# A change to a kernel

A Trainium2 kernel in raw Bass. Each change is traced through the code before it is run; then its result is given, and at the end why.

## The inputs

From the reference program:

~~~python
kernel_name = 'mk_adaln_d1_jaxref_r8_ed8d82'
~~~

The reference program's inputs, by name, type and shape:

~~~text
L0_attn_x: float32 [1, 1024, 256]
L0_attn_Wq: float32 [256, 256]
L0_attn_bq: float32 [256]
L0_attn_Wk: float32 [256, 256]
L0_attn_bk: float32 [256]
L0_attn_Wv: float32 [256, 256]
L0_attn_bv: float32 [256]
L0_attn_Wo: float32 [256, 256]
L0_attn_bo: float32 [256]
L0_attn_slopes: float32 [16]
L0_ffn_router_w: float32 [16, 256]
L0_ffn_expert_bias: float32 [16]
L0_ffn_gate_proj: float32 [16, 256, 224]
L0_ffn_up_proj: float32 [16, 256, 224]
L0_ffn_down_proj: float32 [16, 224, 256]
L0_c: float32 [1, 256]
L0_wmod: float32 [256, 1536]
~~~

## The kernel

This version passes the check below. Parts that the changes do not touch are left out, as marked.

~~~python
from contextlib import ExitStack
import numpy as np
import concourse.bass as bass
from concourse import mybir
F32 = mybir.dt.float32
BF16 = mybir.dt.bfloat16
U32 = mybir.dt.uint32
I32 = mybir.dt.int32
ALU = mybir.AluOpType
ACT = mybir.ActivationFunctionType
AX_X = mybir.AxisListType.X
P = 128
T = 1024
NT = T // P
E = 256
KE = E // P
H = 16
D = E // H
VW = D + 1
CH = 512
NCH = T // CH
TC = CH // P
LN_EPS = 1e-5
GATE_MIN = 0.25
HT = P // D
Q_PARTS = (0, 1, 2, 0, 1, 0)
K_PARTS = (0, 0, 0, 1, 1, 2)
R_QK = 6 * D
R_AL = 6 * TC
R_M = 3
R_ALL = R_QK + R_AL + R_M
W_DIST = T + (NT - 1) * P
DIST0 = (NT - 1) * P
SLOTS = 4
NX = 16
TOPK = 4
INTER = 224
IH = INTER // 2
NTAB = 48
MAX_TILES = (T * TOPK + NX * (P - 1)) // P
def host_constants():
    def bf16_bits(a):
        return (np.ascontiguousarray(a, np.float32).view(np.uint32) >> 16).astype(np.uint16)
    i = np.arange(P)[:, None]
    dist = -np.abs(i - (np.arange(W_DIST)[None, :] - DIST0)).astype(np.float32)
    c = (np.arange(P) % NT)[:, None]
    j = np.arange(T)[None, :]
# ... lines 48 to 57 left out
    return {
        "ident": np.eye(P, dtype=np.float32),
        "dist": dist,
        "alibi_key": alibi_key,
        "alibi_sign": alibi_sign,
# ... lines 63 to 65 left out
        "route": np.concatenate([merge] + [np.broadcast_to(r, (P, r.shape[-1])) for r in (
            np.arange(NX), P * np.arange(NT), np.arange(NTAB), np.arange(P),
            1 + T * np.arange(TOPK)[None, None, :] + P * np.arange(NT)[None, :, None] + np.arange(P)[:, None, None])
            for r in [np.asarray(r).reshape(-1 if np.ndim(r) == 1 else P, *([] if np.ndim(r) == 1 else [-1]))]],
            1).astype(np.float32),
    }
def on_partitions(ap, n):
    return bass.AP(ap.tensor, ap.offset, [[0, n]] + [list(a) for a in ap.ap])
def adaln_block(nc, a, out):
    with ExitStack() as ctx:
        def sb(name, shape, dt=F32):
            return ctx.enter_context(nc.sbuf_tensor(name, shape, dt))
        def sem(name):
            return ctx.enter_context(nc.semaphore(name))
        def dram(name, shape, dt):
            return nc.dram_tensor(name, shape, dt, kind="Internal").ap()
# ... lines 82 to 91 left out
        def carver(flat):
            used = [0]
            def carve(shape, dt=F32):
                n = int(np.prod(shape[1:])) * (1 if dt in (F32, U32, I32) else 2) // (1 if dt in (F32, U32, I32) else 4)
                v = flat[0:shape[0], used[0]:used[0] + n]
                used[0] += n
                assert used[0] <= flat.shape[1]
                v = v if dt == F32 else v.bitcast(dt)
                names = "abcdef"[:len(shape) - 1]
                return v.rearrange(f"p ({' '.join(names)}) -> p {' '.join(names)}",
                                   **{c: m for c, m in zip(names[1:], shape[2:])}) if len(shape) > 2 else v
            return carve
        early = carver(flat_gu)
# ... lines 105 to 130 left out
        rwT = sb("rwT", [P, KE, NX])
        slopes = sb("slopes", [P, H])
        slope_hc = sb("slope_hc", [P, 1])
        ident = sb("ident", [P, P])
        triangle = sb("triangle", [P, 2, P], BF16)
        route = sb("route", [P, NCH * VW + NX + NT + NTAB + P + NT * TOPK])
        merge = route[:, 0:NCH * VW]
        dist = sb("dist", [P, W_DIST])
        table_call = sb("table_call", [1, 1])
        stats = sb("stats", [P, NT, 6])
# ... lines 141 to 148 left out
        v_st = sb("v_st", [P, 2, NT, 32])
        bias_t = sb("bias_t", [P, 2, W_DIST])
        bias_d = sb("bias_d", [P, SLOTS, P])
        slope_now = sb("slope_now", [P, 2, 1])
        junk = sb("junk", [P, 2, CH], BF16)
        mx = sb("mx", [P, 2, NT, NCH])
# ... lines 155 to 164 left out
        xn = v_all
        late = carver(bias_t[:].rearrange("p s n -> p (s n)"))
        attT = late([P, 2, KE, P])
        logits = late([P, NT, NX])
# ... lines 169 to 177 left out
        before = late([P, NT, NX])
# ... lines 179 to 209 left out
        ps = ctx.enter_context(nc.psum_tensor("ps", [P, 8, CH], F32))
# ... lines 211 to 220 left out
        consts_in = sem("consts_in")
        dist_in = sem("dist_in")
        al_in = sem("al_in")
        sign_in = sem("sign_in")
        slopes_in = sem("slopes_in")
        router_in = sem("router_in")
        rows_in = sem("rows_in")
# ... lines 228 to 234 left out
        act_evac = sem("act_evac")
        mod_done = sem("mod_done")
        dve_chain = sem("dve_chain")
        q_bias_done = sem("q_bias_done")
        preload = sem("preload")
        sign_done = sem("sign_done")
        pool_chain = sem("pool_chain")
        raw_mod = sem("raw_mod")
        qk_first = sem("qk_first")
        qk_rest = sem("qk_rest")
        qk_second = sem("qk_second")
        qk_split = sem("qk_split")
        qk_stored = [sem(f"qk_stored{n}") for n in range(3)]
        al_done = sem("al_done")
        al_stored = sem("al_stored")
        v_done = sem("v_done")
        st_in = [sem(f"st_in{s}") for s in range(SLOTS)]
        al_ld = [sem(f"al_ld{s}") for s in range(SLOTS)]
        v_init = sem("v_init")
        slope_cp = sem("slope_cp")
        bias_t_done = sem("bias_t_done")
        bias_d_done = sem("bias_d_done")
        v_staged = sem("v_staged")
        max_ready = sem("max_ready")
        max_used = sem("max_used")
        negm_done = sem("negm_done")
        mT_ready = sem("mT_ready")
        m_chain = sem("m_chain")
        m_evac = sem("m_evac")
        m_stored = sem("m_stored")
        m_in = sem("m_in")
        st_ready = sem("st_ready")
        exp_done = sem("exp_done")
        pv_done = sem("pv_done")
        o_evac = sem("o_evac")
        ot_ready = sem("ot_ready")
        ot_recip = sem("ot_recip")
        ot_used = sem("ot_used")
        settled = sem("settled")
        fin = sem("fin")
        late_in = sem("late_in")
        wo_done = sem("wo_done")
        xg_done = sem("xg_done")
# ... lines 278 to 317 left out
        N_GROUPS = 23
        emptied_by = (["dve"] * 3 + ["act", "dve"] * 2 + ["act"] * 16)
        bank_of = [0, 1, 2, 3, 4, 5, 6, 7, 2, 3, 4, 5, 6, 2, 3, 4, 5, 6, 2, 3, 4, 5, 6]
        def count(group, engine):
            return sum(e == engine for e in emptied_by[:group + 1])
        def wait_emptied(eng, group):
            s = dve_evac if emptied_by[group] == "dve" else act_evac
            eng.wait_ge(s, count(group, emptied_by[group]))
        def settle(eng):
            eng.sem_inc(settled, 1)
        def at(i, c, per=SLOTS, k=1):
            return k * (4 * i + c)
        def is0(i):
            return isinstance(i, int) and i == 0
        def steps(eng, step):
            for c in (-2, -1, 0):
                step(0, c)
            with eng.Fori(0, 3) as i:
                for c in range(1, 1 + SLOTS):
                    step(i, c)
            for c in (1, 2, 3):
                step(3, c)
        def tiles(eng, tile, first, last):
            for k in range(first, 8):
                tile(0, k)
            with eng.Fori(2, MAX_TILES // 4) as i:
                for c in range(4):
                    tile(i, c)
            for k in range(MAX_TILES // 4 * 4, last):
                tile(MAX_TILES // 4, k - MAX_TILES // 4 * 4)
        def kind(i, c):
            if isinstance(i, int):
                h = 4 * i + c
                return h + 2 < H, 0 <= h + 1 < H, h >= 0, h >= 1
            return True, True, True, True
        @block.sync
        def _(sp):
# ... lines 355 to 359 left out
            def load_w(n):
                w = a[("Wq", "Wk", "Wv", "Wo")[n]]
                sp.dma_start(w_raw[:, n], w.rearrange("(k p) e -> p k e", p=P)).then_inc(w_in[n], 16)
# ... lines 363 to 365 left out
            sp.dma_start(wmod[:, :, 2 * E:], wm[:, :, 2 * E:]).then_inc(wmod_in[1], 16)
            sp.dma_start(dist[:], a["dist"]).then_inc(dist_in, 16)
            load_w(2)
            load_w(3)
# ... lines 370 to 373 left out
            def store_qk(n):
                f, first, last = ((0, 0, 2), (0, 2, HT), (1, 0, HT))[n]
                p0, p1 = D * first, D * last
                for w, rows in enumerate((q_rows, k_rows)):
                    sp.wait_ge(qk_split, 4 * f + 2 * w + 2)
                    g = 0
                    for k in (3, 2, 1):
                        src = (qk_part[p0:p1, w, f, 0:k, :] if w == 0 else
                               qk_part[p0:p1, w, f, 3 - k:4 - k, :].broadcast_to([p1 - p0, k, T]))
                        sp.dma_start(rows[g:g + k, P * f + p0:P * f + p1, :].rearrange("g r t -> r g t"),
                                     src).then_inc(qk_stored[n], 16)
                        g += k
            def load_qk(i, c):
                s, h = c % SLOTS, at(i, c)
                sp.dma_start(q_st[0:R_QK, s, :], q_rows[:, bass.ds(h * D, D), :]).then_inc(st_in[s], 16)
                for ch in range(NCH):
                    sp.dma_start(k_st[0:R_QK, ch, s, :], k_rows[:, bass.ds(h * D, D), :]).then_inc(st_in[s], 16)
            def load_al(i, c):
                s, h = c % SLOTS, at(i, c)
                for ch in range(NCH):
                    sp.dma_start(k_st[R_QK:R_QK + R_AL, ch, s, :], al_rows[:, bass.ds(h * NT + ch * TC, TC), :]).then_inc(al_ld[s], 16)
            store_qk(0)
            sp.wait_ge(qk_stored[0], 16 * 6)
# ... lines 397 to 406 left out
            def step(i, c):
                _, rows, _, _ = kind(i, c)
                if not isinstance(i, int) or 2 <= 4 * i + c + 3 < H:
                    if not isinstance(i, int) or 4 * i + c >= 1:
                        sp.wait_ge(st_ready, at(i, c, k=NT))
                    load_qk(i, c + 3)
                    load_al(i, c + 3)
                if rows:
                    g = c + 1
                    sp.wait_ge(m_evac, at(i, g) + 1)
                    sp.dma_start(m_rows[at(i, g)].rearrange("r i x -> (r i) x"), m_row[:]).then_inc(m_stored, 16)
                    sp.wait_ge(m_stored, at(i, g, k=16) + 16)
                    sp.dma_start(q_st[R_QK + R_AL:R_ALL, g % SLOTS, :],
                                 m_rows[at(i, g)].rearrange("r i x -> r (i x)")).then_inc(m_in, 16)
                if is0(i) and c == 0:
                    store_qk(2)
                    sp.wait_ge(qk_stored[2], 16 * 6)
# ... lines 424 to 440 left out
        def _(act):
# ... lines 442 to 451 left out
            for ch in range(NCH):
                g = XT + KE * ch
                act.wait_ge(pe_group, g + 1)
                act.activation(hT[:, 0, CH * ch:CH * ch + CH], ps[:, bank_of[g], :], ACT.Identity,
                               bias=modc[:, 0, 0:1], scale=modc[:, 1, 0:1]).then_inc(act_evac, 1)
            def evac_qk(n, g, w, f, ch):
                act.wait_ge(pe_group, g + 1)
                if n >= 2:
                    act.wait_ge(qk_rest, n - 1)
                bias = q_bias_s[:, f:f + 1] if w == 0 else qk_bias[:, 1, f:f + 1]
                act.activation(qk_f[:, n % 2], ps[:, bank_of[g], :], ACT.Identity, bias=bias,
                               scale=D ** -0.5 if w == 0 else 1.0).then_inc(act_evac, 1)
                act.wait_ge(act_evac, count(g, "act"))
                act.copy(qk_part[:, w, f, 0, CH * ch:CH * ch + CH], qk_f[:, n % 2]).then_inc(qk_first, 1)
            def second_part(n, w, f, ch):
                act.wait_ge(qk_rest, n + 1)
                act.copy(qk_part[:, w, f, 1, CH * ch:CH * ch + CH], qk_r[:, n % 2]).then_inc(qk_second, 1)
            def make_bias_t(i, c, third):
                if not (isinstance(i, int) and 4 * i + c < 2):
                    act.wait_ge(max_used, at(i, c - 1, k=16))
                settle(act)
                w = W_DIST // 3
                act.activation(bias_t[:, c % 2, w * third:w * third + w], dist[:, w * third:w * third + w], ACT.Identity,
                               scale=slopes[:, bass.ds(at(i, c), 1)]).then_inc(bias_t_done, 1)
            act.wait_ge(consts_in, 16 * 4)
            act.wait_ge(q_bias_done, 1)
            for n in range(4):
                evac_qk(n, Q0 + n, n // 2, 0, n % 2)
            act.wait_ge(dist_in, 16)
            act.wait_ge(slopes_in, 16)
            for h in range(2):
                for third in range(3):
                    make_bias_t(0, h, third)
            act.activation(table_call[:], table_call[:], ACT.Exp)
            for w in range(2, 4):
                act.wait_ge(pe_group, WV + w - 1)
                act.copy(wT[:, w].rearrange("p k f -> p (k f)"), ps[:, bank_of[WV + w - 2], :]).then_inc(act_evac, 1)
            act.wait_ge(pe_group, MODB + 1)
            act.copy(modc[:, 2:4, :].rearrange("p m k -> p (m k)"), ps[:, bank_of[MODB], 0:2 * KE]).then_inc(raw_mod, 1)
            act.copy(rwT[:].rearrange("p k n -> p (k n)"), ps[:, bank_of[MODB], 32:32 + KE * NX]).then_inc(act_evac, 1)
            act.wait_ge(pe_group, GATE + 1)
            act.copy(gates[:].rearrange("p g e -> p (g e)"), ps[:, bank_of[GATE], :]).then_inc(act_evac, 1)
            for g in range(4):
                act.wait_ge(pe_group, V0 + g + 1)
                act.copy(v_all[:, 2 * g:2 * g + 2, :].rearrange("p t e -> p (t e)"), ps[:, bank_of[V0 + g], :]).then_inc(act_evac, 1)
            for n in range(4, 8):
                evac_qk(n, Q1 + n - 4, (n - 4) // 2, 1, n % 2)
                if n > 4:
                    second_part(n - 1, (n - 5) // 2, 1, (n - 1) % 2)
            second_part(7, 1, 1, 1)
            for third in range(3):
                make_bias_t(0, 2, third)
            def step(i, c):
                _, rows, probabilities, output = kind(i, c)
                for j in range(NT):
                    if probabilities:
                        first = is0(i) and c == 0
                        act.wait_ge(st_ready, at(i, c, k=NT) + j + 1)
                        if not first or j >= 4:
                            act.wait_ge(pv_done, at(i, c, k=4) + (j - 4) // 2 + 1)
                        act.activation(probs[:, j % 4, :], ps_st[j % 2].rearrange("p b n -> p (b n)"),
                                       ACT.Exp).then_inc(exp_done, 1)
                    if output and j == 1:
                        evac_o(i, c - 1)
                    if j in (3, 5, 7) and (not isinstance(i, int) or 0 <= 4 * i + c and 4 * i + c + 3 < H):
                        make_bias_t(i, c + 3, (j - 3) // 2)
                    if rows and j == 4:
                        evac_rows(i, c + 1)
            def evac_o(i, c):
                act.wait_ge(pv_done, at(i, c, k=4) + 4)
                if not (is0(i) and c == 0):
                    act.wait_ge(ot_ready, at(i, c) + 1)
                act.copy(o_sb[:], ps_o).then_inc(o_evac, 1)
            def evac_rows(i, g):
                act.wait_ge(mT_ready, at(i, g) + 1)
                if not (is0(i) and g == 0):
                    act.wait_ge(m_stored, at(i, g, k=16))
                act.copy(m_row[:], ps_misc[0:R_M * NT, 256:256 + P]).then_inc(m_evac, 1)
            steps(act, step)
            evac_o(3, 3)
            for t in range(NT):
                act.wait_ge(attT_ready, t + 1)
                if t >= 2:
                    act.wait_ge(y1_ready, t - 1)
                act.copy(attT[:, t % 2], ps[:, t % 2, 0:E].rearrange("p (k n) -> p k n", k=KE)).then_inc(attT_evac, 1)
                if t % TC == TC - 1:
# ... lines 538 to 540 left out
            for g in range(4):
                hf, k = g // KE, g % KE
                act.wait_ge(xnT_ready, g + 1)
                act.activation(hT[:, k, CH * hf:CH * hf + CH], ps[:, 4 + g, :], ACT.Identity,
                               bias=modc[:, 2, k:k + 1], scale=modc[:, 3, k:k + 1]).then_inc(xnT_evac, 1)
            act.wait_ge(top_shift, 1)
            act.activation(top_e, top_w, ACT.Exp).then_inc(top_exp, 1)
            def tile(i, c):
                k = 4 * i + c if isinstance(i, int) else None
                if k is None or 0 <= k < MAX_TILES:
                    act.wait_ge(gu_ready, at(i, c) + 1)
# ... lines 552 to 559 left out
                if k is None or k + 1 < MAX_TILES:
                    act.wait_ge(xgT_ready, at(i, c + 1) + 1)
                    if k is None or k + 1 >= 2:
                        act.wait_ge(gu_ready, at(i, c + 1) - 1)
                    act.activation(xT[:, (c + 1) % 2, 0, :], ps[:, 0, 0:P], ACT.Identity,
                                   bias=modc[:, 2, 0:1], scale=modc[:, 3, 0:1]).then_inc(xT_act, 1)
            tiles(act, tile, -1, MAX_TILES + 1)
        @block.gpsimd
        def _(pool):
            pool.dma_start(al_sign[:], a["alibi_sign"]).then_inc(sign_in, 16)
            pool.dma_start(slope_hc[:], bass.AP(a["slopes"].tensor, a["slopes"].offset, [[1, H], [0, NT], [1, 1]])).then_inc(sign_in, 16)
            pool.dma_start(slopes[:], on_partitions(a["slopes"], P)).then_inc(slopes_in, 16)
            for n, b in enumerate(("bq", "bk")):
                pool.dma_start(qk_bias[:, n, :], a[b].rearrange("(k p) -> p k", p=P), allow_slow_non_contiguous=True).then_inc(consts_in, 16)
            pool.dma_start(v_bias[:], on_partitions(a["bv"], P)).then_inc(consts_in, 16)
            pool.dma_start(o_bias[:], on_partitions(a["bo"], P)).then_inc(consts_in, 16)
            pool.dma_start(x_bias[:], on_partitions(a["expert_bias"], P)).then_inc(late_in, 16)
            pool.dma_start(triangle[:].rearrange("p a b -> p (a b)"), a["triangle"].bitcast(BF16)).then_inc(late_in, 16)
            pool.dma_start(route[:], a["route"]).then_inc(late_in, 16)
            pool.memset(v_st[:], 0.0).then_inc(v_init, 1)
            pool.wait_ge(v_init, 1)
            pool.memset(v_st[:, :, :, D:D + 1], 1.0).then_inc(v_init, 1)
            def make_bias_d(i, c):
                s = c % 2
                if not (isinstance(i, int) and 4 * i + c < 2):
                    pool.wait_ge(bias_d_done, at(i, c) - 1)
                pool.tensor_copy(slope_now[:, s, :], slopes[:, bass.ds(at(i, c), 1)]).then_inc(slope_cp, 1)
                pool.wait_ge(slope_cp, at(i, c) + 1)
                if not isinstance(i, int) or 4 * i + c >= SLOTS:
                    pool.wait_ge(st_ready, at(i, c - 3, k=NT))
                settle(pool)
                pool.tensor_scalar(bias_d[:, c % SLOTS, :], dist[:, DIST0:DIST0 + P], slope_now[:, s, :], None,
                                   ALU.mult).then_inc(bias_d_done, 1)
            def stage_v(i, c):
                if not isinstance(i, int) or 4 * i + c >= 2:
                    pool.wait_ge(pv_done, at(i, c - 1, k=4))
                pool.tensor_copy(v_st[:, c % 2, :, 0:D], v_all[:, :, bass.ds(at(i, c, k=D), D)]).then_inc(v_staged, 1)
            chain = [0]
            def link(ins):
                chain[0] += 1
                ins.then_inc(pool_chain, 1)
                pool.wait_ge(pool_chain, chain[0])
            pool.wait_ge(al_in, 16)
            pool.wait_ge(sign_in, 32)
            link(pool.tensor_scalar(al_key[:], al_key[:], slope_hc[:, 0:1], None, ALU.mult))
            link(pool.tensor_copy(al_part[:, 0, :], al_key[:]))
            link(pool.tensor_tensor(al_rest[:], al_key[:], al_part[:, 0, :], ALU.subtract))
            def third_part(n, w, f, ch):
                pool.wait_ge(qk_second, n + 1)
                pool.tensor_tensor(qk_part[:, w, f, 2, CH * ch:CH * ch + CH], qk_r[:, n % 2],
                                   qk_part[:, w, f, 1, CH * ch:CH * ch + CH], ALU.subtract).then_inc(qk_split, 1)
            def rest_of(n, w, f, ch):
                pool.wait_ge(qk_first, n + 1)
                pool.wait_ge(qk_split, n - 1)
                pool.tensor_tensor(qk_r[:, n % 2], qk_f[:, n % 2], qk_part[:, w, f, 0, CH * ch:CH * ch + CH],
                                   ALU.subtract).then_inc(qk_rest, 1)
            for n in range(4):
                third_part(n, n // 2, 0, n % 2)
            link(pool.tensor_copy(al_part[:, 1, :], al_rest[:]))
            pool.tensor_tensor(al_part[:, 2, :], al_rest[:], al_part[:, 1, :], ALU.subtract).then_inc(al_done, 1)
            pool.wait_ge(consts_in, 16 * 4)
            for g in range(4):
                pool.wait_ge(act_evac, count(V0 + g, "act"))
                last = pool.tensor_tensor(v_all[:, 2 * g:2 * g + 2, :], v_all[:, 2 * g:2 * g + 2, :],
                                          v_bias[:].unsqueeze(1).broadcast_to([P, 2, E]), ALU.add)
                last.then_inc(v_done, 1)
            pool.wait_ge(v_init, 2)
            pool.wait_ge(v_done, 4)
            stage_v(0, 0)
            stage_v(0, 1)
            pool.wait_ge(dist_in, 16)
            pool.wait_ge(slopes_in, 16)
            for h in range(3):
                make_bias_d(0, h)
            for n in range(4, 8):
                rest_of(n, (n - 4) // 2, 1, n % 2)
                if n > 4:
                    third_part(n - 1, (n - 5) // 2, 1, (n - 1) % 2)
            third_part(7, 1, 1, 1)
            pool.wait_ge(raw_mod, 1)
            pool.tensor_scalar(modc[:, 3, :], modc[:, 3, :], 1.0, None, ALU.add).then_inc(raw_mod, 1)
            pool.wait_ge(act_evac, count(GATE, "act"))
            link(pool.tensor_scalar(gsign[:], gates[:], 0.0, 2.0, ALU.is_ge, ALU.mult))
            link(pool.tensor_scalar(gsign[:], gsign[:], -1.0, None, ALU.add))
            link(pool.tensor_tensor(gabs[:], gates[:], gsign[:], ALU.mult))
            link(pool.tensor_scalar(gabs[:], gabs[:], GATE_MIN, None, ALU.max))
            link(pool.tensor_tensor(gates[:], gabs[:], gsign[:], ALU.mult))
            pool.wait_ge(act_evac, count(WO, "act"))
            pool.tensor_tensor(wo_sb[:], wT[:, 3], gates[:, 0:1, :].broadcast_to([P, KE, E]), ALU.mult).then_inc(wo_done, 1)
            link(pool.tensor_tensor(o_bias[:], o_bias[:], gates[:, 0, :], ALU.mult))
            pool.wait_ge(xh_done, NT)
            pool.tensor_tensor(x_sb[:], x_sb[:], o_bias[:].unsqueeze(1).broadcast_to([P, NT, E]), ALU.add).then_inc(xg_done, 1)
            def load_expert(i, c):
                n = at(i, c)
                for half, name in enumerate(("gate_proj", "up_proj")):
                    pool.dma_start(w_gu[:, bass.ds(n, 1), :, INTER * half:INTER * half + INTER],
                                   a[name][bass.ds(n, 1)].rearrange("x (k p) n -> p x k n", p=P)).then_inc(w_done, 16)
                pool.dma_start(w_dn[0:IH, bass.ds(n, 1), :, :],
                               a["down_proj"][bass.ds(n, 1)].rearrange("x (k p) n -> p x k n", p=IH)).then_inc(w_done, 16)
            def step(i, c):
                static = isinstance(i, int)
                h = 4 * i + c if static else None
                if static and h == 0:
                    for n in range(3):
                        pool.wait_ge(qk_stored[n], 16 * 6)
                    pool.wait_ge(al_stored, 16)
                    pool.wait_ge(wo_done, 1)
                    pool.wait_ge(pe_group, N_GROUPS)
                if not static or 1 <= h and h + 1 < H:
                    stage_v(i, c + 1)
                if not static or 0 <= h and h + 3 < H:
                    make_bias_d(i, c + 3)
                if not static or h >= 0:
                    load_expert(i, c)
            steps(pool, step)
            pool.wait_ge(tab_done, 1)
            pool.wait_ge(xn_stored, 32)
            def tile(i, c):
                k = 4 * i + c if isinstance(i, int) else None
                if k is None or 0 <= k + 3 < MAX_TILES:
                    s = (c + 3) % 4
                    if k is None or k + 3 >= 4:
                        pool.wait_ge(xgT_ready, at(i, c + 3) - 3)
                        pool.wait_ge(idx_cp, at(i, c + 3))
                    settle(pool)
                    pool.tensor_copy(idx[:, s, :].unsqueeze(1), tab_i[:, bass.ds(at(i, c + 3), 1), :]).then_inc(idx_cp, 1)
                    pool.wait_ge(idx_cp, at(i, c + 3) + 1)
                    settle(pool)
                    pool.indirect_dma_start(xg[:, s, :], None, xn_rows,
                                            bass.IndirectOffsetOnAxis(ap=idx[:, s, 0:1].bitcast(U32), axis=0),
                                            bounds_check=T - 1, oob_is_err=False).then_inc(gathered[s], 16)
                if k is None or 0 <= k - 3 < MAX_TILES:
                    s = (c - 3) % 4
                    pool.wait_ge(y_evac, at(i, c - 3) + 1)
                    settle(pool)
                    pool.tensor_copy(idx_s[:, s, :].unsqueeze(1), tab_i[:, bass.ds(at(i, c - 3), 1), 1:2]).then_inc(idx_s_cp, 1)
                    pool.wait_ge(idx_s_cp, at(i, c - 3) + 1)
                    settle(pool)
                    pool.indirect_dma_start(z_rows, bass.IndirectOffsetOnAxis(ap=idx_s[:, s, :].bitcast(U32), axis=0),
                                            y_sb[:, s, :], None, bounds_check=TOPK * T - 1,
                                            oob_is_err=False).then_inc(scattered[s], 16)
            tiles(pool, tile, -3, MAX_TILES + 3)
        @block.vector
        def _(dve):
# ... lines 704 to 706 left out
            def link(ins):
                chain[0] += 1
                ins.then_inc(dve_chain, 1)
                dve.wait_ge(dve_chain, chain[0])
# ... lines 711 to 721 left out
            for t in range(NT):
                dve.tensor_scalar(xh[:, t, :], x_sb[:, t, :], mv[:, t, 0:1], rstd[:, t:t + 1],
                                  ALU.subtract, ALU.mult).then_inc(xh_done, 1)
            for w in range(2):
                dve.wait_ge(pe_group, WQ + w + 1)
                dve.tensor_copy(wT[:, w].rearrange("p k f -> p (k f)"), ps[:, bank_of[WQ + w], :]).then_inc(dve_evac, 1)
            dve.wait_ge(sign_in, 32)
            link(dve.tensor_scalar(al_sign[:], al_sign[:], slope_hc[:, 0:1], None, ALU.mult))
            link(dve.tensor_copy(sign_part[:, 0, :], al_sign[:]))
            link(dve.tensor_tensor(al_sign[:], al_sign[:], sign_part[:, 0, :], ALU.subtract))
# ... lines 732 to 740 left out
            for ch in range(NCH):
                g = XT + KE * ch + 1
                dve.wait_ge(pe_group, g + 1)
                dve.tensor_scalar(hT[:, 1, CH * ch:CH * ch + CH], ps[:, bank_of[g], :], modc[:, 1, 1:2], modc[:, 0, 1:2],
                                  ALU.mult, ALU.add).then_inc(dve_evac, 1)
            dve.tensor_copy(cond_bc[:], cond_silu[:].unsqueeze(2).broadcast_to([P, KE, P])).then_inc(bc_done, 1)
            dve.tensor_copy(ident_b[:], ident[:])
            dve.wait_ge(consts_in, 16 * 4)
            dve.tensor_scalar(q_bias_s[:], qk_bias[:, 0, :], D ** -0.5, None, ALU.mult).then_inc(q_bias_done, 1)
            for n in range(4):
                w, ch = n // 2, n % 2
                dve.wait_ge(qk_first, n + 1)
                if n >= 2:
                    dve.wait_ge(qk_split, n - 1)
                dve.tensor_tensor(qk_r[:, n % 2], qk_f[:, n % 2], qk_part[:, w, 0, 0, CH * ch:CH * ch + CH],
                                  ALU.subtract).then_inc(qk_rest, 1)
                dve.wait_ge(qk_rest, n + 1)
                dve.tensor_copy(qk_part[:, w, 0, 1, CH * ch:CH * ch + CH], qk_r[:, n % 2]).then_inc(qk_second, 1)
            def step(i, c):
                maxima, rows, _, output = kind(i, c)
                g = c + 2
                for q in range(NT):
                    if maxima:
                        if q == 0:
                            dve.wait_ge(bias_t_done, at(i, g, k=3) + 3)
                        for half in range(NCH):
                            n = 2 * q + half
                            dve.wait_ge(max_ready, at(i, g, k=16) + n + 1)
                            settle(dve)
                            off = DIST0 + CH * half - P * q
                            dve.tensor_tensor_reduce(
                                junk[:, half, :], ps_max[half], bias_t[:, g % 2, off:off + CH], 1.0, -3.0e38,
                                ALU.add, ALU.max, mx[:, g % 2, q, half:half + 1]).then_inc(max_used, 1)
                            if rows and n == 0:
                                total_max(i, c + 1)
                            elif rows and n < 5:
                                split_rows(i, c + 1, n - 1)
                    elif rows and q == 0:
                        total_max(i, c + 1)
                        for n in range(4):
                            split_rows(i, c + 1, n)
                    if output and q == 6:
                        normalise(i, c - 1)
            def total_max(i, g):
                dve.wait_ge(max_used, at(i, g, k=16) + 16)
                dve.tensor_reduce(negm[:, g % 2, :], mx[:, g % 2], AX_X, ALU.max, negate=True).then_inc(negm_done, 1)
            def split_rows(i, g, n):
                full, rest, part = negm[:, g % 2, :], m_rest[:], m_part[:, g % 2]
                if n == 0:
                    dve.wait_ge(negm_done, at(i, g) + 1)
                    settle(dve)
                else:
                    dve.wait_ge(m_chain, at(i, g, k=4) + n)
                (dve.tensor_copy(part[:, 0, :], full) if n == 0 else
                 dve.tensor_tensor(rest, full, part[:, 0, :], ALU.subtract) if n == 1 else
                 dve.tensor_copy(part[:, 1, :], rest) if n == 2 else
                 dve.tensor_tensor(part[:, 2, :], rest, part[:, 1, :], ALU.subtract)).then_inc(m_chain, 1)
            def normalise(i, c):
                dve.wait_ge(ot_ready, at(i, c) + 2)
                if not (is0(i) and c == 0):
                    dve.wait_ge(ot_used, at(i, c) + 1)
                dve.reciprocal(rsum[:], ps_ot[:, :, :, D]).then_inc(ot_recip, 1)
                dve.wait_ge(ot_recip, at(i, c) + 1)
                dve.tensor_tensor(attn[:, :, :, bass.ds(at(i, c, k=D), D)].rearrange("p c t d -> p t c d"),
                                  ps_ot[:, :, :, 0:D], rsum[:].unsqueeze(3).broadcast_to([P, TC, NCH, D]),
                                  ALU.mult).then_inc(ot_used, 1)
            steps(dve, step)
            normalise(3, 3)
            for t in range(NT):
# ... lines 810 to 815 left out
                if t % TC == TC - 1:
# ... lines 817 to 824 left out
                    for n in range(TC * hf, TC * hf + TC):
                        dve.tensor_scalar(xn[:, n, :], x_sb[:, n, :], mv[:, n, 0:1], rstd[:, n:n + 1],
                                          ALU.subtract, ALU.mult).then_inc(xn_done, 1)
            dve.wait_ge(late_in, 16 * 3)
            for hf in range(NCH):
# ... lines 830 to 840 left out
            def consts(n):
                col[0] += n
                return route[:, col[0] - n:col[0]]
# ... lines 844 to 853 left out
            link(dve.reciprocal(top_s, top_s))
            dve.tensor_tensor(top_w, top_e, top_s.unsqueeze(2).broadcast_to([P, NT, TOPK]), ALU.mult)
            dve.wait_ge(before_ready, 1)
            counts = ps[:, 3, 0:NX]
# ... lines 858 to 861 left out
            link(dve.tensor_copy(before, ps[:, 2, 0:P].rearrange("p (t x) -> p t x", t=NT)))
            link(dve.tensor_tensor_scan(ends, starts, n_tiles, 0.0, ALU.mult, ALU.add))
            link(dve.tensor_tensor(starts, ends, n_tiles, ALU.subtract))
            link(dve.tensor_scalar(starts, starts, float(P), None, ALU.mult))
            link(dve.tensor_tensor(before, before, starts.unsqueeze(1).broadcast_to([P, NT, NX]), ALU.add))
            link(dve.tensor_tensor(hot_a, hot, before.unsqueeze(2).broadcast_to([P, NT, TOPK, NX]), ALU.mult))
            link(dve.tensor_reduce(pos, hot_a, AX_X, ALU.add))
            link(dve.tensor_copy(pos_i, pos))
# ... lines 870 to 873 left out
            for n in range(NT * TOPK):
# ... lines 875 to 878 left out
                dve.tensor_scalar(hot_hi[:, n % 2, :], c_tiles, hi_f[:, t, j:j + 1], c_rows[:, n:n + 1],
                                  ALU.is_equal, ALU.mult).then_inc(hot_done, 1)
            link(dve.tensor_tensor(ended.rearrange("p (k x) -> p k x", k=NTAB), ends[0:1].unsqueeze(1).broadcast_to([1, NTAB, NX]),
                                   c_tiles[0:1].unsqueeze(2).broadcast_to([1, NTAB, NX]), ALU.is_le))
# ... lines 883 to 886 left out
            link(dve.tensor_copy(tab_f, ps[:, 4, 0:NTAB]))
            link(dve.tensor_scalar(tab_e, tab_f, 0.0, 2.0 * TOPK * T, ALU.is_equal, ALU.mult))
            link(dve.scalar_tensor_tensor(out=tab_f, in0=tab_f, scalar=-1.0, in1=tab_e, op0=ALU.add, op1=ALU.add))
            link(dve.tensor_copy(tab_i[:, :, 1], tab_f))
            dve.tensor_scalar(tab_i[:, :, 0], tab_i[:, :, 1], T - 1, None, ALU.bitwise_and).then_inc(tab_done, 1)
            def tile(i, c):
                k = 4 * i + c if isinstance(i, int) else None
                if k is None or 0 <= k < MAX_TILES:
                    dve.wait_ge(silu2_done, at(i, c) + 1)
                    if k is None or k >= 2:
                        dve.wait_ge(hidT_ready, at(i, c) - 1)
                    dve.tensor_tensor(hid[:, c % 2, :], silu[:, c % 2, :], ps[:, 2 + c % 2, INTER:2 * INTER],
                                      ALU.mult).then_inc(hid_done, 1)
                if k is None or k + 1 < MAX_TILES:
                    dve.wait_ge(xgT_ready, at(i, c + 1) + 1)
                    if k is None or k + 1 >= 2:
                        dve.wait_ge(gu_ready, at(i, c + 1) - 1)
                    dve.tensor_scalar(xT[:, (c + 1) % 2, 1, :], ps[:, 1, 0:P], modc[:, 3, 1:2], modc[:, 2, 1:2],
                                      ALU.mult, ALU.add).then_inc(xT_dve, 1)
                if k is None or 0 <= k - 2 < MAX_TILES:
                    s = (c - 2) % 4
                    dve.wait_ge(y_ready, at(i, c - 2) + 1)
                    if k is None or k - 2 >= 4:
                        dve.wait_ge(scattered[s], (i + (c - 2) // 4) * 16)
                    dve.tensor_tensor(y_sb[:, s, :], ps[:, 6 + c % 2, 0:E], gates[:, 1, :], ALU.mult).then_inc(y_evac, 1)
            tiles(dve, tile, -1, MAX_TILES + 2)
            for t in range(NT):
                s = t % 6
                dve.wait_ge(z_in[s], 16 * (t // 6 + 1))
                for j in range(TOPK):
                    ins = dve.scalar_tensor_tensor(out=x_sb[:, t, :], in0=z_sb[s][:, j, :], scalar=top_w[:, t, j:j + 1],
                                                   in1=x_sb[:, t, :], op0=ALU.mult, op1=ALU.add)
                    if j < TOPK - 1:
                        link(ins)
                ins.then_inc(acc_done, 1)
        @block.tensor
        def _(pe):
            def group(g):
                b = bank_of[g]
                if b in bank_of[:g]:
                    wait_emptied(pe, max(n for n in range(g) if bank_of[n] == b))
                return ps[:, b, :]
            def transpose_w(w, g):
                pe.wait_ge(w_in[w], 16)
                b = group(g)
                for k in range(KE):
                    for f in range(KE):
                        last = pe.transpose(b[:, k * E + f * P:k * E + f * P + P],
                                            w_raw[:, w, f, k * P:k * P + P], ident[:])
                last.then_inc(pe_group, 1)
            def modulations(b, first, n):
                for m in range(KE * n):
                    for k in range(KE):
                        o = (KE * first + m) * P
                        last = pe.matmul(b[:, m:m + 1], wmod[:, k, o:o + P], cond_silu[:, k:k + 1],
                                         start=(k == 0), stop=(k == KE - 1))
                return last
            def project_t(g, w, f, ch, k):
                b = group(g) if k == 0 else ps[:, bank_of[g], :]
                ins = pe.matmul(b, wT[:, w, k, f * P:f * P + P], hT[:, k, CH * ch:CH * ch + CH],
                                start=(k == 0), stop=(k == KE - 1))
                if k == KE - 1:
                    ins.then_inc(pe_group, 1)
            def later_group(n):
# ... lines 951 to 958 left out
                elif n == 1:
# ... lines 960 to 965 left out
                    last.then_inc(pe_group, 1)
                else:
                    pe.wait_ge(act_evac, count(WV, "act"))
                    b = group(V0 + n - 2)
# ... lines 970 to 998 left out
            def step(i, c):
                maxima, rows, probabilities, output = kind(i, c)
                if is0(i) and c == 0:
                    pe.wait_ge(act_evac, count(N_GROUPS - 1, "act"))
                    pe.wait_ge(rows_in, 16 * 2)
                    pe.wait_ge(late_in, 16 * 3)
                for j in range(NT):
                    if maxima:
                        scores(i, c + 2, j, 0)
                    if is0(i) and c == -2:
                        n = j // KE
                        project_t(Q1 + n, n // NCH, 1, n % NCH, j % KE)
                    if probabilities:
                        scores_t(i, c, j)
                    if maxima:
                        scores(i, c + 2, j, 1)
                    if probabilities:
                        own_tile(i, c, j)
                        if j % 2 == 1 and j >= 3:
                            sum_pv(i, c, (j - 3) // 2)
                    if output and j == 1:
                        sum_pv(i, c - 1, 3)
                    if rows and j == 3:
                        rows_t(i, c + 1)
                    if output and j == 5:
                        merge_o(i, c - 1)
            def loaded(i, c):
                pe.wait_ge(st_in[c % SLOTS], 48 * (i + c // SLOTS) + 48)
            def scores(i, c, q, half):
                s = c % SLOTS
                if q == 0 and half == 0:
                    loaded(i, c)
                n = 2 * q + half
                if n >= 2 or not (is0(i) and c == 0):
                    pe.wait_ge(max_used, at(i, c, k=16) + n - 1)
                pe.matmul(ps_max[half], q_st[0:R_QK, s, q * P:q * P + P],
                          k_st[0:R_QK, 0, s, CH * half:CH * half + CH], start=True, stop=True).then_inc(max_ready, 1)
            def scores_t(i, c, j):
                s = c % SLOTS
                if j == 0:
                    pe.wait_ge(m_in, at(i, c, k=16) + 16)
                    pe.wait_ge(al_ld[s], 32 * (i + c // SLOTS) + 32)
                    pe.wait_ge(bias_d_done, at(i, c) + 1)
                if j >= 2 or not (is0(i) and c == 0):
                    pe.wait_ge(exp_done, at(i, c, k=NT) + j - 1)
                for ch in range(NCH):
                    pe.matmul(ps_st[j % 2][:, ch, :], k_st[0:R_ALL, ch, s, j * P:j * P + P],
                              q_st[0:R_ALL, s, CH * ch:CH * ch + CH], start=True, stop=j // TC != ch)
            def own_tile(i, c, j):
                t = j % TC
                pe.matmul(ps_st[j % 2][:, j // TC, t * P:t * P + P], ident[:], bias_d[:, c % SLOTS, :],
                          start=False, stop=True).then_inc(st_ready, 1)
            def sum_pv(i, c, pair):
                if pair == 0:
                    pe.wait_ge(v_staged, at(i, c) + 1)
                    if not (is0(i) and c == 0):
                        pe.wait_ge(o_evac, at(i, c))
                pe.wait_ge(exp_done, at(i, c, k=NT) + 2 * pair + 2)
# ... lines 1057 to 1063 left out
            def rows_t(i, g):
                pe.wait_ge(m_chain, at(i, g, k=4) + 4)
                if not (is0(i) and g < 2):
                    pe.wait_ge(ot_used, at(i, g) - 1)
                if is0(i) and g == 0:
                    pe.wait_ge(act_evac, count(Q0, "act"))
                pe.matmul(ps_misc[0:R_M * NT, 256:256 + P], m_part[:, g % 2].rearrange("p r i -> p (r i)"), ident_b[:],
                          start=True, stop=True).then_inc(mT_ready, 1)
            def merge_o(i, c):
                pe.wait_ge(o_evac, at(i, c) + 1)
                if not (is0(i) and c == 0):
                    pe.wait_ge(ot_used, at(i, c) + 1)
                nr = c + 2
                if not (isinstance(i, int) and 4 * i + nr >= H):
                    pe.wait_ge(m_evac, at(i, nr) + 1)
                for t in range(TC):
                    last = pe.matmul(ps_ot[:, t].rearrange("p c d -> p (c d)"), o_sb[:, t * P:t * P + P], merge[:],
                                     start=True, stop=True)
                last.then_inc(ot_ready, 1)
# ... lines 1083 to 1132 left out
            def expert(i, c):
                return pe.value_load(exp_i[0:1, bass.ds(at(i, c), 1)], min_val=0, max_val=NX - 1)
            def tile(i, c):
                k = 4 * i + c if isinstance(i, int) else None
                if k is None or 0 <= k < MAX_TILES:
                    e = expert(i, c)
# ... lines 1139 to 1175 left out
_INPUTS = {"x": "L0_attn_x", "Wq": "L0_attn_Wq", "Wk": "L0_attn_Wk", "Wv": "L0_attn_Wv", "Wo": "L0_attn_Wo",
# ... lines 1177 to 1180 left out
def kernel(**inputs):
# ... lines 1182 to 1187 left out
    aps = {n: nc.dram_tensor(f"in_{n}", v.shape, mybir.dt.from_np(v.dtype), kind="ExternalInput").ap()
           for n, v in arrays.items()}
    out = nc.dram_tensor("out_0", (T, E), F32, kind="ExternalOutput").ap()
# ... lines 1191 to 1194 left out
~~~

## The check

Each version is built for the chip and then run in the instruction-level simulator with its race detector on. The run must end, and the outputs must be finite and agree with the reference within bounds. A version can fail by a data race, a semaphore race, a deadlock, NaN or inf, wrong values, a read of memory that it has not written, or a refusal by the build. The simulator fills memory that was never written with NaN and refuses most reads of bytes that still belong to an earlier tile.

## Change 1, to the kernel above

~~~diff
--- before.py
+++ after.py
@@ -253,6 +253,7 @@
         v_init = sem("v_init")
         slope_cp = sem("slope_cp")
         bias_t_done = sem("bias_t_done")
+        bias_p_done = sem("bias_p_done")
         bias_d_done = sem("bias_d_done")
         v_staged = sem("v_staged")
         max_ready = sem("max_ready")
@@ -472,7 +473,7 @@
                 settle(act)
                 w = W_DIST // 3
                 act.activation(bias_t[:, c % 2, w * third:w * third + w], dist[:, w * third:w * third + w], ACT.Identity,
-                               scale=slopes[:, bass.ds(at(i, c), 1)]).then_inc(bias_t_done, 1)
+                               scale=slopes[:, bass.ds(at(i, c), 1)]).then_inc(bias_t_done if third < 2 else bias_p_done, 1)
             act.wait_ge(consts_in, 16 * 4)
             act.wait_ge(q_bias_done, 1)
             for n in range(4):
@@ -513,7 +514,7 @@
                                        ACT.Exp).then_inc(exp_done, 1)
                     if output and j == 1:
                         evac_o(i, c - 1)
-                    if j in (3, 5, 7) and (not isinstance(i, int) or 0 <= 4 * i + c and 4 * i + c + 3 < H):
+                    if j in (3, 5) and (not isinstance(i, int) or 0 <= 4 * i + c and 4 * i + c + 3 < H):
                         make_bias_t(i, c + 3, (j - 3) // 2)
                     if rows and j == 4:
                         evac_rows(i, c + 1)
@@ -579,12 +580,19 @@
             pool.memset(v_st[:], 0.0).then_inc(v_init, 1)
             pool.wait_ge(v_init, 1)
             pool.memset(v_st[:, :, :, D:D + 1], 1.0).then_inc(v_init, 1)
+            def take_slope(i, c):
+                if not (isinstance(i, int) and 4 * i + c < 2):
+                    pool.wait_ge(bias_d_done, at(i, c) - 1)
+                pool.tensor_copy(slope_now[:, c % 2, :], slopes[:, bass.ds(at(i, c), 1)]).then_inc(slope_cp, 1)
+                pool.wait_ge(slope_cp, at(i, c) + 1)
+            def make_bias_p(i, c):
+                s = c % 2
+                w = 2 * W_DIST // 3
+                pool.wait_ge(max_used, at(i, c - 1, k=16))
+                settle(pool)
+                pool.tensor_scalar(bias_t[:, s, w:], dist[:, w:], slope_now[:, s, :], None, ALU.mult).then_inc(bias_p_done, 1)
             def make_bias_d(i, c):
                 s = c % 2
-                if not (isinstance(i, int) and 4 * i + c < 2):
-                    pool.wait_ge(bias_d_done, at(i, c) - 1)
-                pool.tensor_copy(slope_now[:, s, :], slopes[:, bass.ds(at(i, c), 1)]).then_inc(slope_cp, 1)
-                pool.wait_ge(slope_cp, at(i, c) + 1)
                 if not isinstance(i, int) or 4 * i + c >= SLOTS:
                     pool.wait_ge(st_ready, at(i, c - 3, k=NT))
                 settle(pool)
@@ -617,6 +625,11 @@
                 third_part(n, n // 2, 0, n % 2)
             link(pool.tensor_copy(al_part[:, 1, :], al_rest[:]))
             pool.tensor_tensor(al_part[:, 2, :], al_rest[:], al_part[:, 1, :], ALU.subtract).then_inc(al_done, 1)
+            pool.wait_ge(dist_in, 16)
+            pool.wait_ge(slopes_in, 16)
+            for h in range(3):
+                take_slope(0, h)
+                make_bias_d(0, h)
             pool.wait_ge(consts_in, 16 * 4)
             for g in range(4):
                 pool.wait_ge(act_evac, count(V0 + g, "act"))
@@ -627,10 +640,6 @@
             pool.wait_ge(v_done, 4)
             stage_v(0, 0)
             stage_v(0, 1)
-            pool.wait_ge(dist_in, 16)
-            pool.wait_ge(slopes_in, 16)
-            for h in range(3):
-                make_bias_d(0, h)
             for n in range(4, 8):
                 rest_of(n, (n - 4) // 2, 1, n % 2)
                 if n > 4:
@@ -659,16 +668,18 @@
             def step(i, c):
                 static = isinstance(i, int)
                 h = 4 * i + c if static else None
+                if not static or 1 <= h and h + 1 < H:
+                    stage_v(i, c + 1)
+                if not static or 0 <= h and h + 3 < H:
+                    take_slope(i, c + 3)
+                    make_bias_p(i, c + 3)
+                    make_bias_d(i, c + 3)
                 if static and h == 0:
                     for n in range(3):
                         pool.wait_ge(qk_stored[n], 16 * 6)
                     pool.wait_ge(al_stored, 16)
                     pool.wait_ge(wo_done, 1)
                     pool.wait_ge(pe_group, N_GROUPS)
-                if not static or 1 <= h and h + 1 < H:
-                    stage_v(i, c + 1)
-                if not static or 0 <= h and h + 3 < H:
-                    make_bias_d(i, c + 3)
                 if not static or h >= 0:
                     load_expert(i, c)
             steps(pool, step)
@@ -762,7 +773,8 @@
                 for q in range(NT):
                     if maxima:
                         if q == 0:
-                            dve.wait_ge(bias_t_done, at(i, g, k=3) + 3)
+                            dve.wait_ge(bias_t_done, at(i, g, k=2) + 2)
+                            dve.wait_ge(bias_p_done, at(i, g) + 1)
                         for half in range(NCH):
                             n = 2 * q + half
                             dve.wait_ge(max_ready, at(i, g, k=16) + n + 1)
~~~

### Trace

1. The hunks, in order.
 - Semaphores: `bias_p_done` is new.
 - `make_bias_t` (ACT): third 2 now increments `bias_p_done`; thirds 0 and 1 keep `bias_t_done`.
 - ACT `step`: the condition `j in (3, 5, 7)` becomes `j in (3, 5)`, so third 2 of heads 3 to 15 leaves ACT.
 - Pool helpers: `take_slope` is split out of `make_bias_d` (`slope_now`, `slope_cp`, `bias_d_done`). The new `make_bias_p` writes `bias_t[:, s, w:]` and increments `bias_p_done`.
 - Pool prelude: the `dist_in` and `slopes_in` waits and the three bias_d tiles move ahead of the v_bias work.
 - Pool `step`: `stage_v` and the bias work move ahead of the waits of head 0.
 - DVE `step`: the wait becomes `bias_t_done` at 2g+2 plus `bias_p_done` at g+1.

2. Shapes of the split. W_DIST = 1024 + 7*128 = 1920, so each ACT third has 640 columns. Pool's `w = 2 * W_DIST // 3` is 1280, so Pool writes 1280..1919, exactly third 2. ACT writes 0..639 and 640..1279. Every column of `bias_t` has a writer, and the regions are disjoint. `dist`, `slope_now` and `bias_t` are all in SBUF, and Pool already does a `tensor_scalar` with a [P, 1] fp32 scalar in `make_bias_d`. The Trainium skill's GPSIMD page bars only PSUM, so this operand is legal.

3. `slope_now` on Pool. For head 3, `take_slope` waits `bias_d_done >= 2` (heads 0 and 1 done), copies into slot 1, and waits `slope_cp >= 4`. Then `make_bias_p(0,3)` and `make_bias_d(0,3)` read slot 1. Can head 5's copy overwrite slot 1 before head 3's readers end? It waits `bias_d_done >= 4`, and `make_bias_p` precedes `make_bias_d` on Pool. Each core handles its own 16 partitions in sequence, so the copy follows both reads on each core.

4. Prelude. For heads 0, 1 and 2, `take_slope` waits nothing, nothing, then `bias_d_done >= 1`. Each `make_bias_d` has index below SLOTS, so no `st_ready` wait. `dist_in` and `slopes_in` now stand directly in front of these three, so every byte read has been loaded. The moved block needs only DMA completions, so it cannot form a cycle with ACT or DVE.

5. Overwrite of `bias_t` by Pool. `pool.wait_ge(max_used, at(i, c - 1, k=16))` for head 3 is 16*2 = 32: DVE has finished the 32 reductions of heads 0 and 1, and slot 1 was read by head 1. For head 4 the count is 48, heads 0 to 2, and slot 0 was last read by head 2. For head 15 it is 16*14 = 224, through head 13. The overwrite is ordered behind the readers.

6. Moved waits of Pool's head 0. `make_bias_p(0,3)` now stands before `qk_stored`, `al_stored`, `wo_done` and `pe_group`. It needs `max_used` 32, from DVE's steps -2 and -1, which need PE scores and the ACT bias of heads 0 and 1. Nothing printed there needs Pool's step 0. For head 1, `stage_v(0,2)` waits `pv_done >= 4`, which PE gives from head 0 with bias_d tile 0 already made. `make_bias_d(0,4)` waits `st_ready >= 8`, all of head 0. No cycle is visible. The expert loads remain behind the moved waits.

7. Counts on the DVE waits. `bias_t_done` receives two per head on ACT: 2 for head 0, 6 through head 2, 32 through head 15. The wait 2g+2 matches. `bias_p_done` receives one per head: ACT for heads 0, 1 and 2 (the prelude loops still run `range(3)`), Pool for heads 3 to 15. The total is 16 and the last wait is 16, so the totals agree.

8. Two engines increment `bias_p_done`. Question: is ACT's third increment (head 2) ordered before Pool's first (head 3)? ACT's `make_bias_t(0, 2, third)` stands after `second_part(7, 1, 1, 1)` and waits only `max_used >= 16`. Pool's head 3 increment needs `max_used >= 32`. Those 32 come from DVE on heads 0 and 1, whose bias waits are `bias_t_done >= 2`, `bias_p_done >= 1`, then 4 and 2. Neither covers head 2.

9. Other paths that could supply that order. Pool's program before step 0 waits `qk_second >= 8` in `third_part(7, ...)`; ACT gives that increment just before head 2's bias, so it orders only ACT's earlier work. `raw_mod`, `act_evac` for GATE and WO, and `xh_done` also come from earlier work. On PE, `scores` for head 1 waits `st_in` and `max_used`; `rows_t(0,0)` waits `m_chain` and `act_evac` of Q0. The first ACT product after head 2's bias is `m_evac` from `evac_rows(0,0)`, which is used by SP's row store and later by `merge_o`, not by head 1's maxima. DVE in step -1 runs `total_max(0,0)` and `split_rows`, which wait only DVE's own counters. No printed edge orders ACT's head 2 increment before Pool's head 3 increment. Left-out lines of `later_group` and of SP around the first loads are not relied on.

10. What that does at g = 2. DVE waits `bias_t_done >= 6` and `bias_p_done >= 3`. The value 3 can be ACT 0, 1, 2, or ACT 0, 1 plus Pool 3. `bias_t_done >= 6` covers thirds 0 and 1 of head 2, but third 2 is the next ACT instruction and may be unfinished. If Pool's increment arrives first, DVE reads columns 1280..1919 of slot 0 while they are still written; for q = 0, half = 0 the offset is 896 and the read spans 896..1407, touching them. The wait can therefore be met by different increments.

11. Later heads. Pool's head 4 increment needs `max_used` 48, and g = 3 needs `bias_p_done >= 4`, which takes all of ACT's three plus Pool's first. From there one engine increments in order. The defect stays at the handover of head 2 to head 3.

12. Reuse of `bias_t` as `late`. `attT` and its neighbours are written after attention ends. DVE has waited `bias_p_done >= 16` and finished all maxima by then, so Pool's last write is behind them through the PE and DVE chain.

13. Weighing. The shapes, the counts and the buffer reuse hold. The handover of `bias_p_done` from ACT to Pool is unordered, and DVE's wait for 3 lies in the gap. The typical schedule may have ACT first, since Pool still has gate work and the wait for 32, so values would probably stay right. The missing order is nevertheless present on every schedule, and a happens-before detector should report the semaphore before any data difference. The forecast is a semaphore race on `bias_p_done`.

Verdict before the run: it fails with a semaphore race (chance of passing: 10 in 100).

### Result

The version failed with a semaphore race.

~~~text
SemaphoreRace: Pool (I-1160) increments semaphore 153:bias_p_done from 3 to 4 and is not ordered after DVE (I-1949)'s wait for it >= 3, which can be met by Activation (I-439) (incremented it to 3) and also by this update: on hardware the wait may pass after either.
~~~

## Trying a fix

Steps 8 to 10 found it: the Pool increment from 3 to 4 (I-1160) is head 3's in `make_bias_p`, the DVE wait for 3 (I-1949) is head 2's, and Activation (I-439) made head 2's increment. Pool must count that third increment first; `make_bias_p` is the handover.

~~~diff
--- before.py
+++ after.py
@@ -589,4 +589,5 @@
                 s = c % 2
                 w = 2 * W_DIST // 3
+                pool.wait_ge(bias_p_done, at(i, c))
                 pool.wait_ge(max_used, at(i, c - 1, k=16))
                 settle(pool)
~~~

Head 3 now waits for 3, which only ACT's three increments can supply, so Pool's increment is ordered after every increment that DVE's wait counted. Each later head h waits for h, its predecessor's increment. ACT's head 2 bias needs only `max_used` 16 and Pool's prelude work, so no cycle appears in the printed lines. The remaining risk is a second fault around the moved head 0 waits, where lines are left out. Chance of passing: 85 in 100.

The patched version passed the check.

The pass confirms the wait; the patched version was not run on a chip. It cures the fault and gives up Pool's freedom to write head 3's third before ACT finishes head 2's.

"Pool must count" is too strong: separate counters would also do. "ACT's head 2 bias needs only" is wrong: ACT first passes other waits, such as `act.wait_ge(pe_group, g + 1)`.

## Why change 1 failed

An increment that a `>=` wait did not count, but that could meet it in place of one that it counted, has to be ordered after that wait, or after the increments that it counted. The message gives the first half; the passing run bears out the second.

Before the change all three thirds counted on `bias_t_done`, raised by ACT alone. A chip could be harmed: DVE's first reduction of head 2 could read columns 1280..1407 of slot 0 still holding head 0's bias.

The trace in hindsight. Steps 8 to 10 decided it.

Step 10, "DVE reads columns 1280..1919", is too wide: only the read of 896..1407 is exposed. The next read waits for `scores(0, 2, 0, 1)`, which PE issues behind `scores_t(0, 0, 0)` and its wait for `m_in`. That count leads back through SP to ACT's `evac_rows(0, 0)`, which follows head 2's bias.

Step 4, "needs only DMA completions": the block also waits Pool's own `slope_cp` and, for head 2, `bias_d_done >= 1`. No cycle follows, and the patched version ran to its end.

Step 11 holds, but leaves out why Pool's head 4 cannot make 4 with ACT's third missing. `max_used` 48 needs PE's last `scores` of head 2, which stands behind `scores_t(0, 0, 7)` and its wait `exp_done >= 6`, and ACT issues head 0's exponentials after head 2's bias. The other wait at g = 3, `bias_t_done >= 8`, closes it too, since ACT is strict FIFO and head 3's thirds follow head 2's.

The first result settles step 9's doubt: no left-out line orders the pair. It also bears out step 13's guess that ACT would be first.

To carry over. When part of a buffer's production moves from one engine to another while both keep incrementing one semaphore, check each wait at the handover: whether the new engine's first increment is ordered after the old engine's last one, or after the wait that counts it.
